# A change to a kernel

A Trainium2 kernel in raw Bass. Each change is traced through the code before it is run; then its result is given, and at the end why.

## The inputs

The reference program's inputs, by name, type and shape:

~~~text
x: float32 [8, 112, 512]
ctx_2048: float32 [8, 375, 512]
L0_xattn_q_w: float32 [512, 512]
L0_xattn_q_b: float32 [512]
L0_xattn_k_w: float32 [512, 512]
L0_xattn_k_b: float32 [512]
L0_xattn_v_w: float32 [512, 512]
L0_xattn_v_b: float32 [512]
L0_xattn_k_img_w: float32 [512, 512]
L0_xattn_k_img_b: float32 [512]
L0_xattn_v_img_w: float32 [512, 512]
L0_xattn_v_img_b: float32 [512]
L0_xattn_o_w: float32 [512, 512]
L0_xattn_o_b: float32 [512]
L0_xattn_norm_q_w: float32 [512]
L0_xattn_norm_k_w: float32 [512]
L0_xattn_norm_k_img_w: float32 [512]
L0_ffn_W1: float32 [8, 512, 1024]
L0_ffn_b1: float32 [8, 1024]
L0_ffn_W2: float32 [8, 1024, 1024]
L0_ffn_b2: float32 [8, 1024]
L0_ffn_W3: float32 [8, 1024, 512]
L0_ffn_b3: float32 [8, 512]
L0_ffn_Wg: float32 [512, 8]
L0_ffn_bg: float32 [8]
~~~

## The kernel

This version passes the check below. Parts that the changes do not touch are left out, as marked.

~~~python
from contextlib import ExitStack
import concourse.bass as bass
from concourse import mybir
F32 = mybir.dt.float32
F32R = mybir.dt.float32r
U32 = mybir.dt.uint32
I32 = mybir.dt.int32
ALU = mybir.AluOpType
ACT = mybir.ActivationFunctionType
AX = mybir.AxisListType
P = 128
B, L, D = 8, 112, 512
NC = D // P
NH, HD = 16, 32
IMG, KEYS = 257, 375
TXT = KEYS - IMG
IMGE = IMG + 1
KT = 3
TAIL = KEYS - 2 * P
KP = KEYS + 1
TOK = L + KEYS
E, H = 8, 1024
T = B * L
BLOCK = 256
# ... lines 25 to 29 left out
V_QB, V_KB, V_KIB, V_VB, V_VIB, V_NQ, V_NK, V_NKI = range(8)
# ... lines 31 to 43 left out
LAG = 2
FIRST, LAST, DONE = 0, B - 1, B
# ... lines 46 to 62 stand in the diff
    with ExitStack() as ctx:
        def sb(name, shape, dt=F32):
            return ctx.enter_context(nc.sbuf_tensor(name, shape, dt))
        def psum(name, shape):
            return ctx.enter_context(nc.psum_tensor(name, shape, F32))
        def sem(name):
            return ctx.enter_context(nc.semaphore(name))
        slots_d = nc.dram_tensor("slots_d", ((MAX_BLOCKS + 1) * BLOCK, D), F32).ap()
        xn2_d = nc.dram_tensor("xn2_d", (B, L, D), F32).ap()
        x1_d = nc.dram_tensor("x1_d", (B, L, D), F32).ap()
        vlast_d = nc.dram_tensor("vlast_d", (B, D), F32).ap()
# ... lines 74 to 80 stand in the diff
        a2 = sb("a2", [P, 2, NC, L], F32R)
        ident, ones = sb("ident", [P, P]), sb("ones", [P, P])
        upper, iota = sb("upper", [P, P]), sb("iota", [P, P])
        vec = sb("vec", [P, 8, NC])
        vbias, nq = sb("vbias", [P, NC]), sb("nq", [P, NC])
        obr = sb("obr", [P, D])
        wgs, bgr = sb("wgs", [P, NC, E]), sb("bgr", [P, E])
        b12s = sb("b12s", [P, E, 16])
        pidx, lneps, mhalf = sb("pidx", [P, 1]), sb("lneps", [P, 1]), sb("mhalf", [P, 4])
# ... lines 90 to 96 stand in the diff
        off = [0]
        def part(n):
            off[0] += n
            return scr[:, off[0] - n:off[0]]
        kn, vn = [None, None], [None, None]
        for i in (1, 0):
            even_at = off[0]
            kn[i] = part(NC * KP).rearrange("p (c k) -> p c k", c=NC)
            vn[i] = part(KT * D).rearrange("p (t d) -> p t d", t=KT)
        cr = part(NC * KEYS).rearrange("p (c k) -> p c k", c=NC)
        sq = part(NC * TOK).rearrange("p (c k) -> p c k", c=NC)
# ... lines 108 to 118 stand in the diff
        assert off[0] <= 14304
        lg = scr[:, 14304:14368].rearrange("p (b e) -> p b e", b=B)
        xt = xr[:, 0:NC * L].rearrange("p (c q) -> p c q", c=NC)
# ... lines 122 to 125 left out
        halves = c2[:, :].rearrange("p (i n) -> p i n", i=2)
        cH, cL = ((halves[:, i, 0:NC * IMGE].rearrange("p (c k) -> p c k", c=NC),
# ... lines 128 to 136 left out
        multiples, count = scr[:, 1200:1200 + FULL], scr[:, 1208:1208 + E]
        nblk, ends, base = scr[:, 840:848], scr[:, 848:856], scr[:, 856:864]
        slotf = scr[:, 864:880].rearrange("p (c b) -> p c b", c=2)
        cmpb = scr[:, 896:896 + 16 * E].rearrange("p (j e) -> p j e", e=E)
        ebf = scr[:, 1024:1040]
# ... lines 142 to 148 stand in the diff
        back = scr[:, off[0]:off[0] + 6 * D].rearrange("p (b d) -> p b d", b=6)
        rows_n = [back[:, i, :] for i in range(6)] + [xb, x1]
# ... lines 151 to 159 left out
        xTL = c2[:, 1024:2048].rearrange("p (c n) -> p c n", c=NC)
        b3s = xn
# ... lines 162 to 187 stand in the diff
        def taken(eng, name, b):
# ... lines 189 to 210 stand in the diff
            for i, m in enumerate(ORDER):
                if i >= 2:
                    sp.wait_ge(S["wh_done"], i - 1)
                    sp.wait_ge(S["wl_done"], i - 1)
                sp.dma_start(raw_w[i % 2], wT[m]).then_inc(wraw_in[i % 2], 16)
                if i == 0:
                    sp.dma_start(cr, ctxT[0]).then_inc(S["c_in"], 16)
                if i == 1:
# ... lines 219 to 231 stand in the diff
                    for r in range(0, ROWS, B):
                        n = min(B, ROWS - r)
                        sp.dma_start(by_partition[:, r:r + n, :], xr[:, :].unsqueeze(1).to_broadcast([P, n, D])).then_inc(S["zero_stored"], 16)
# ... lines 235 to 243 stand in the diff
                    sp.wait_ge(S["k_done"], NC * B)
                    for pc in range(3):
# ... lines 246 to 252 stand in the diff
                        sp.dma_start(back[0:L], xn2_d[0:6].rearrange("b l d -> l b d")).then_inc(S["rows_in"], 16)
# ... lines 254 to 275 stand in the diff
                    sp.wait_ge(S["eh_done"], pc - 3)
# ... lines 277 to 296 left out
                    sp.sem_inc(S["held"], 1)
            for slot in range(3):
                sp.wait_ge(raw_in[slot], 16 * 2 * (used + 1))
                sp.sem_inc(S["held"], 1)
# ... lines 301 to 303 left out
                sp.sem_inc(S["held"], 1)
            sp.sem_inc(S["experts_over"], 1)
# ... lines 306 to 311 left out
            sp.sem_inc(S["held"], 1)
            sp.wait_ge(S["b3_in"], 16 * (used + 1))
            sp.sem_inc(S["held"], 1)
            sp.wait_ge(S["out_done"], 16 * B)
        @block.gpsimd
        def _(pool):
# ... lines 318 to 327 left out
            pool.wait_ge(S["consts"], 1)
            def rstd(b_count, mv, ve, rs, tag):
                pool.wait_ge(S[tag + "_mv"], b_count)
# ... lines 331 to 371 stand in the diff
            for c in range(2):
# ... lines 373 to 383 left out
        def _(act):
# ... lines 385 to 393 left out
            def stage(name, b, p):
# ... lines 395 to 410 left out
                if name in ("qt", "kt"):
                    rows = L if name == "qt" else TXT
                    act.wait_ge(tile_ready[bank], cnt + 1)
                    act.activation(xn[0:rows, :], tiles[0:rows, bank, :], ACT.Copy).then_inc(tile_free[bank], 1)
                if name in ("k0", "k1", "k2", "k3"):
                    act.wait_ge(tile_ready[bank], cnt + 1)
                    c = int(name[1])
# ... lines 418 to 452 stand in the diff
            def body(b, p):
                for h in range(NH):
                    if h == 9 and has_tail(b):
                        act.wait_ge(S["gate_in"], b)
                        act.activation(xt, pvb[:, 0:NC * L].rearrange("p (c q) -> p c q", c=NC), ACT.Copy).then_inc(S["xt_done"], 1)
                    if h == 14 and has_prep(b):
                        split_queries(b + 1, 1 - p)
# ... lines 460 to 476 stand in the diff
                        split_ctx(act, b + 2, 0)
# ... lines 478 to 483 stand in the diff
                        for pc in range(3):
                            convert(0, pc)
                    if fixed(b, -1) and h == 15:
# ... lines 487 to 493 stand in the diff
                act.wait_ge(S["xT_ready"], j + 1)
                act.activation(xTH, xTb[:, :, :].rearrange("p b (c n) -> p (b c) n", n=BLOCK), ACT.Copy).then_inc(S["xTh_done"], 1)
            act.sem_inc(S["gel_done"], 4)
# ... lines 497 to 518 left out
                            split_input(j + 1)
# ... lines 520 to 531 stand in the diff
            dve.tensor_scalar(nq[:, :], vec[:, V_NQ, :], float(HD) ** -0.5, None, ALU.mult).then_inc(S["nq_done"], 1)
# ... lines 533 to 539 stand in the diff
                dve.sem_inc(S["aggr"], 1)
# ... lines 541 to 546 left out
                dve.tensor_tensor(wL(ORDER[i]), raw_w[i % 2], wH(ORDER[i]).bitcast(F32), ALU.subtract).then_inc(S["wl_done"], 1)
# ... lines 548 to 550 left out
            dve.wait_ge(S["x_in"], 16)
            ln_stats(1, xb, st1, mv1, "ln1")
            split_weights(1)
# ... lines 554 to 563 stand in the diff
                bank, cnt = tile_use(name, b)
                tile = tiles[:, bank, :]
                if name in ("v0", "v1", "v2", "qt", "kt", "k0", "k1", "k2", "k3"):
                    return
                if name == "o":
                    dve.wait_ge(tile_ready[bank], cnt + 1)
                    dve.wait_ge(S["xr_ob"], b)
# ... lines 571 to 583 stand in the diff
                    dve.tensor_tensor(xs2[:, 1, :, :], tile[:, 0:NC * L].rearrange("p (c q) -> p c q", c=NC),
                                      xs2[:, 0, :, :].bitcast(F32), ALU.subtract).then_inc(tile_free[bank], 1)
# ... lines 586 to 595 left out
            def split_keys_low(b, p, c):
                dve.wait_ge(S["kh_done"], NC * b + c + 1)
                dve.tensor_tensor(kL[:, c % 2, :], kn[p][:, c, :], kH[:, c % 2, :].bitcast(F32), ALU.subtract).then_inc(S["kl_done"], 1)
# ... lines 599 to 620 stand in the diff
            def body(b, p):
                for h in range(NH):
# ... lines 623 to 627 left out
                    if h == 12 and has_prep(b):
                        dve.wait_ge(S["squares"], (NC + 2) * (b + 2))
# ... lines 630 to 659 stand in the diff
                        ln_stats(b + 2, xb, st1, mv1, "ln1")
                    if h == 3 and has_prep(b) and not fixed(b, -1):
# ... lines 662 to 672 left out
                        dve.tensor_tensor(sq[:, 0, :], sq[:, 0, :], sq[:, 2, :], ALU.add).then_inc(S["sum_a"], 1)
# ... lines 674 to 676 left out
                    if h == 15 and has_tail(b) and not fixed(b, DONE):
                        dve.wait_ge(S["rows_stored"], 16 * b)
                    if fixed(b, DONE) and h in (2, 3, 8):
# ... lines 680 to 690 stand in the diff
                ins.then_inc(S["route"], 1)
                dve.wait_ge(S["route"], steps[0])
# ... lines 693 to 707 left out
            for b in range(B):
                last = dve.max_index(topi[0:L, b, :], top[0:L, b, :], gw[0:L, b, :])
# ... lines 710 to 713 left out
            number = bc(iota[0:L, 0:E].unsqueeze(1), full)
            dve.tensor_tensor(sel1[0:L], bc(tif[0:L, :, 0:1], full), number, ALU.is_equal)
# ... lines 716 to 722 stand in the diff
            after(dve.tensor_tensor(upto, notbelow, bc(nblk.unsqueeze(1), [P, E, E]), ALU.mult))
            after(dve.tensor_reduce(ends, upto, AX.X, ALU.add))
# ... lines 725 to 772 left out
        def _(pe):
            def three(out, wh, wl, xh, xl, start, stop):
                pe.matmul(out, wh, xh, start=start, stop=False)
                pe.matmul(out, wh, xl, start=False, stop=False)
                return pe.matmul(out, wl, xh, start=False, stop=stop)
            def stage(name, lo, hi, b, p):
# ... lines 779 to 814 left out
                elif name[0] == "v":
# ... lines 816 to 818 left out
                    for c in range(lo, hi):
# ... lines 820 to 822 left out
                        mm = pe.matmul(tile[0:rows, :], cl, wh[:, c, :], start=False, stop=(c == NC - 1))
                elif name == "ms":
                    pe.wait_ge(S["sum_b"], n + 1)
# ... lines 826 to 879 stand in the diff
                    elif has_heads(b):
# ... lines 881 to 885 left out
                    for name, lo, hi in FILL[h]:
                        if has(name, b):
                            if fixed(b, FIRST) and (name, lo) == ("v2", 0):
                                pe.wait_ge(S["wl_done"], 5)
                            if fixed(b, -1) and lo == 0 and name in ("qt", "kt", "v0"):
                                pe.wait_ge(S["wl_done"], 2 + ("qt", "kt", "v0").index(name))
# ... lines 892 to 904 stand in the diff
                    if h == 0 and fixed(b, FIRST):
                        pe.wait_ge(S["small_in"], 64)
                    if h == 5 and fixed(b, FIRST):
                        pe.wait_ge(S["wl_done"], 6)
                if fixed(b, -1):
                    pe.wait_ge(S["xll"], 1)
                    wh, wl = wv(WVI)
                    for c in range(NC):
                        pe.matmul(pvb[0:B, :], xl2[:, 0, c, :], wh[:, c, :], start=(c == 0), stop=False)
                        pe.matmul(pvb[0:B, :], xl2[:, 0, c, :], wl[:, c, :], start=False, stop=False)
# ... lines 915 to 928 stand in the diff
                pe.wait_ge(S["xTl_done"], j)
                for c in range(NC):
                    for t in range(2):
                        mm = pe.transpose(xTb[:, c // 2, (c % 2) * BLOCK + t * P:(c % 2) * BLOCK + (t + 1) * P],
# ... lines 933 to 1010 left out
~~~

## The check

Each version is built for the chip and then run in the instruction-level simulator with its race detector on. The run must end, and the outputs must be finite and agree with the reference within bounds. A version can fail by a data race, a semaphore race, a deadlock, NaN or inf, wrong values, a read of memory that it has not written, or a refusal by the build. The simulator fills memory that was never written with NaN and refuses most reads of bytes that still belong to an earlier tile.

## Change 1, to the kernel above

~~~diff
--- before.py
+++ after.py
@@ -46,17 +46,17 @@
 def tile_use(name, b):
     i = SLOT[name]
     before_o = i - (i > SLOT["o"])
-    if isinstance(b, int) and b < FIRST:
+    if b < FIRST:
         g = before_o - 1
-    elif isinstance(b, int) and b == FIRST:
+    elif b == FIRST:
         g = len(SLOT) - 2 + before_o
-    elif isinstance(b, int) and b >= LAST:
+    elif b >= LAST:
         g = 15 * LAST + 12 + {"v2": 0, "o": b - LAST + 1}[name]
     else:
-        return i % 3, 5 * b + 4 + i // 3
-    return g % 3, g // 3
+        g = 15 * b + 12 + i
+    return g % 2, g // 2
 FULL = -(-T // BLOCK)
-PARTS = (slice(0, IMGE), slice(2 * P, KEYS))
+PARTS = (slice(0, IMGE), slice(IMG, KEYS))
 ROWS = (MAX_BLOCKS + 1) * BLOCK // P
 ZERO_STORES = -(-ROWS // B)
 def cross_attention_moe(nc, x, ctxT, ctx_last, wT, vecs, o_b, wg, bg, experts, b12, b3, out):
@@ -74,7 +74,7 @@
         w2 = sb("w2", [P, 12 * PIECE], F32R)
         c2 = sb("c2", [P, 2 * NC * (IMGE + TAIL)], F32R)
         scr = sb("scr", [P, 14368])
-        kq = sb("kq", [P, 4 * KP + 2 * NC * L + 4 * 4 * L], F32R)
+        kq = sb("kq", [P, 4 * KP + 2 * NC * L], F32R)
         xb, xn, xr, x1 = sb("xb", [P, D]), sb("xn", [P, D]), sb("xr", [P, D]), sb("x1", [P, D])
         xs2 = sb("xs2", [P, 2, NC, L], F32R)
         qn = sb("qn", [P, 2, NC, L])
@@ -90,7 +90,11 @@
         st1, mv1, ve1, rs1 = sb("st1", [P, 6]), sb("mv1", [P, 2]), sb("ve1", [P, 1]), sb("rs1", [P, 1])
         st2, mv2, ve2, rs2 = sb("st2", [P, 6]), sb("mv2", [P, 2]), sb("ve2", [P, 1]), sb("rs2", [P, 1])
         msb, rr = sb("msb", [P, 4]), sb("rr", [P, 4])
-        nmax, sums, rsum = sb("nmax", [P, 4, 2]), sb("sums", [P, 4, 2]), sb("rsum", [P, 4, 2])
+        nmax, sums = sb("nmax", [P, 2, 4, 2]), sb("sums", [P, 2, 2, 4])
+        vx = sb("vx", [P, 2, D])
+        rx = sb("rx", [P, 2, 4, HD])
+        rbc, pvn, af = sb("rbc", [P, 2 * L]), sb("pvn", [P, 2 * L]), sb("af", [P, L])
+        rms = sb("rms", [P, TOK])
         xlT = sb("xlT", [P, NC, B])
         xl2 = sb("xl2", [P, 2, NC, B], F32R)
         vlast = x1[0:B, :]
@@ -108,11 +112,8 @@
         kH = kq[:, 0:2 * KP].rearrange("p (c k) -> p c k", c=2)
         kL = kq[:, 2 * KP:4 * KP].rearrange("p (c k) -> p c k", c=2)
         qH, qL = (kq[:, 4 * KP + i * NC * L:4 * KP + (i + 1) * NC * L].rearrange("p (c q) -> p c q", c=NC) for i in range(2))
-        qz_at = 4 * KP + 2 * NC * L
-        qzH, qzL = (kq[:, qz_at + i * 8 * L:qz_at + (i + 1) * 8 * L].rearrange("p (c j q) -> p c j q", c=2, j=4) for i in range(2))
         sqf = sq.rearrange("p c k -> p (c k)")
         ssum = sqf[:, 0:512]
-        diag = sqf[:, 2 * TOK:2 * TOK + 512]
         probs_at = off[0]
         probs = part(4 * KT * P).rearrange("p (s k) -> p s k", s=4)
         probT = part(8 * KT * L).rearrange("p (s t q) -> p s t q", s=8, t=KT)
@@ -142,7 +143,6 @@
         topi = sb("topi", [P, B, E], U32)
         slotu = sb("slotu", [P, 2, B], U32)
         topw = sb("topw", [P, 2, B])
-        rows_of = sb("rows_of", [P, 4])
         ebi = sb("ebi", [1, 16], I32)
         off[0] = even_at
         raw = [part(PIECE) for _ in range(4)]
@@ -162,26 +162,26 @@
         rows_y = [scr[:, even_at + i * D:even_at + (i + 1) * D] for i in range(12)] + [xs[:, 0, :], xs[:, 1, :]] + [
             gel[:, 2 * i:2 * i + 2, :].rearrange("p s n -> p (s n)") for i in range(2)]
         rows_x = [scr[:, i * D:(i + 1) * D] for i in range(5)] + [ys[:, 0, :], ys[:, 1, :], xb]
-        tiles = psum("tiles", [P, 3, 512])
-        scores = psum("scores", [P, 2, 512])
-        ptb = psum("ptb", [P, 2, 512])
+        tiles = psum("tiles", [P, 2, 512])
+        scores = psum("scores", [P, 4, 512])
+        ptb = psum("ptb", [P, 512])
         pvb = psum("pvb", [P, 512])
-        hid = [tiles[:, 0, :], tiles[:, 1, :], tiles[:, 2, :], pvb[:, :]]
-        xTb = scores
-        yb = ptb
+        hid = [tiles[:, 0, :], tiles[:, 1, :], ptb[:, :], pvb[:, :]]
+        xTb = scores[:, 0:2, :]
+        yb = scores[:, 2:4, :]
         S = {n: sem(n) for n in (
-            "vec_in", "small_in", "aggr", "rows_done", "held", "experts_over", "wh_done", "wl_done", "xl_in", "xlh", "xll", "consts", "zeroed", "zero_stored",
+            "vec_in", "small_in", "aggr", "held", "experts_over", "wh_done", "wl_done", "xl_in", "xlh", "xll", "consts", "zeroed", "zero_stored",
             "vbias_done", "nq_done", "vlast_mm", "vlast_sb", "vlast_out",
             "x_in", "c_in", "ch_done", "cl_done", "xr_in", "xr_ob", "ln1_stats", "ln1_mv", "ln1_var", "ln1_rstd", "xn_done",
             "ln2_stats", "ln2_mv", "ln2_var", "ln2_rstd", "xh_done",
-            "squares", "sum_a", "sum_b", "r_done", "diag_done", "q_done", "k_done", "qz_done", "qh_done", "ql_done", "kh_done", "kl_done", "rows_stored", "rows_in",
-            "vrow_in", "s_ready", "max_done", "exp_done", "rsum_done", "p_ready", "t_ready", "pt_done",
-            "pv_ready", "ah_done", "al_done", "x1_stored",
+            "squares", "sum_a", "sum_b", "r_done", "rms_done", "q_done", "k_done", "qh_done", "ql_done", "kh_done", "kl_done", "rows_stored", "rows_in",
+            "vrow_in", "s_ready", "max_done", "exp_done", "rsum_done", "t_ready", "pt_done",
+            "pv_ready", "rb_done", "pv_read", "a_done", "cleared", "ah_done", "al_done", "x1_stored",
             "xg_done", "gate_in", "lg_done", "xt_done", "gate_ready", "route", "g_exp", "rank_ready", "slotu_done", "slots_done", "scattered", "b3_in",
             "eh_done", "el_done", "y_piece", "hid_ready", "gel_done", "hh_done", "hl_done",
             "xs_in", "xT_ready", "xTh_done", "xTl_done", "y_sb", "y_out", "x1_in", "fin_a", "fin_b", "out_done")}
-        tile_ready = [sem(f"tile_ready{i}") for i in range(3)]
-        tile_free = [sem(f"tile_free{i}") for i in range(3)]
+        tile_ready = [sem(f"tile_ready{i}") for i in range(2)]
+        tile_free = [sem(f"tile_free{i}") for i in range(2)]
         wraw_in = [sem(f"wraw_in{i}") for i in range(2)]
         raw_in = [sem(f"raw_in{i}") for i in range(4)]
         fin_in = [sem(f"fin_in{i}") for i in range(B)]
@@ -189,22 +189,18 @@
             bank, cnt = tile_use(name, b)
             eng.wait_ge(tile_free[bank], cnt + 1)
         block = ctx.enter_context(nc.Block())
-        def bodies(eng, body):
-            body(-1, 1)
-            body(FIRST, 0)
-            with eng.Fori(0, (B - 2) // 2) as i:
-                body(2 * i + 1, 1)
-                body(2 * i + 2, 0)
-            body(LAST, 1)
-            body(DONE, 0)
-        fixed = lambda b, v: isinstance(b, int) and b == v
+        def bodies(body):
+            for b in range(-1, DONE + 1):
+                body(b, b % 2)
+        fixed = lambda b, v: b == v
         has_prep = lambda b: not (fixed(b, LAST) or fixed(b, DONE))
         has_tail = lambda b: not (fixed(b, -1) or fixed(b, FIRST))
         has_heads = lambda b: not (fixed(b, -1) or fixed(b, DONE))
         has = lambda name, b: {"o": has_tail, "v2": has_heads}.get(name, has_prep)(b)
+        c_part = lambda halves: (halves[0], halves[1][:, :, 1:TAIL])
         def split_ctx(act, n, i):
             act.wait_ge(S["c_in"], 16 * n)
-            act.activation(cH[i], cr[:, :, PARTS[i]], ACT.Copy).then_inc(S["ch_done"], 1)
+            act.activation(c_part(cH)[i], cr[:, :, PARTS[i]], ACT.Copy).then_inc(S["ch_done"], 1)
         @block.sync
         def _(sp):
             sp.dma_start(vec[:, :, :], vecs).then_inc(S["vec_in"], 16)
@@ -219,13 +215,17 @@
                     sp.dma_start(xb[0:L, :], x[0]).then_inc(S["x_in"], 16)
                     sp.dma_start(xlT[:, :, :], ctx_last).then_inc(S["xl_in"], 16)
             def body(b, p):
+                if has_heads(b):
+                    if b > 1:
+                        sp.wait_ge(S["pv_ready"], NC * (b - 1))
+                    sp.dma_start(vx[0:1, p, :], vlast_d[b:b + 1, :]).then_inc(S["vrow_in"], 16)
                 if has_prep(b):
-                    if not isinstance(b, int) or b < LAST - 1:
+                    if b < LAST - 1:
                         sp.wait_ge(S["ch_done"], 2 * (b + 2))
                         sp.wait_ge(S["cl_done"], 2 * (b + 2))
-                        sp.dma_start(cr, ctxT[bass.ds(b + 2, 1)].rearrange("a p c k -> (a p) c k")).then_inc(S["c_in"], 16)
+                        sp.dma_start(cr, ctxT[b + 2]).then_inc(S["c_in"], 16)
                         sp.wait_ge(S["xn_done"], b + 2)
-                        sp.dma_start(xb[0:L, :], x[bass.ds(b + 2, 1)].rearrange("a p d -> (a p) d")).then_inc(S["x_in"], 16)
+                        sp.dma_start(xb[0:L, :], x[b + 2]).then_inc(S["x_in"], 16)
                 if fixed(b, -1):
                     sp.wait_ge(S["zeroed"], 1)
                     by_partition = slots_d.rearrange("(p r) d -> p r d", p=P)
@@ -235,9 +235,7 @@
                     sp.wait_ge(S["vlast_sb"], 1)
                     sp.dma_start(vlast_d, vlast).then_inc(S["vlast_out"], 16)
                     sp.wait_ge(S["vlast_out"], 16)
-                if has_heads(b):
-                    taken(sp, "v2", b)
-                    sp.dma_start(vn[p][0:1, KT - 1, :], vlast_d[bass.ds(b, 1), :]).then_inc(S["vrow_in"], 16)
+                    sp.wait_ge(S["cleared"], 1)
                 if fixed(b, LAST):
                     sp.wait_ge(S["pv_ready"], NC * LAST)
                     sp.wait_ge(S["cl_done"], 2 * B)
@@ -246,7 +244,7 @@
                         sp.dma_start(raw[pc], experts[0, pc]).then_inc(raw_in[pc], 16)
                 if has_tail(b):
                     taken(sp, "o", b)
-                    sp.dma_start(x1_d[bass.ds(b - 1, 1)].rearrange("a p d -> (a p) d"), x1[0:L, :]).then_inc(S["x1_stored"], 16)
+                    sp.dma_start(x1_d[b - 1], x1[0:L, :]).then_inc(S["x1_stored"], 16)
                     if fixed(b, DONE):
                         sp.wait_ge(S["pv_ready"], NC * B)
                         sp.wait_ge(S["rows_stored"], 16 * LAST)
@@ -254,22 +252,14 @@
                         sp.dma_start(xb[0:L, :], xn2_d[6]).then_inc(S["rows_in"], 16)
                     else:
                         sp.wait_ge(S["xg_done"], b)
-                        sp.dma_start(xn2_d[bass.ds(b - 1, 1)].rearrange("a p d -> (a p) d"), x1[0:L, :]).then_inc(S["rows_stored"], 16)
+                        sp.dma_start(xn2_d[b - 1], x1[0:L, :]).then_inc(S["rows_stored"], 16)
                 if has_heads(b):
                     if has_tail(b):
                         sp.wait_ge(S["gate_ready"], b)
                     if fixed(b, FIRST):
                         sp.wait_ge(S["zero_stored"], 16 * ZERO_STORES)
-                    sp.dma_start(xr[0:L, :], x[bass.ds(b, 1)].rearrange("a p d -> (a p) d")).then_inc(S["xr_in"], 16)
-            body(-1, 1)
-            body(FIRST, 0)
-            with sp.Fori(0, (B - 2) // 2 - 1) as i:
-                body(2 * i + 1, 1)
-                body(2 * i + 2, 0)
-            body(LAST - 2, 1)
-            body(LAST - 1, 0)
-            body(LAST, 1)
-            body(DONE, 0)
+                    sp.dma_start(xr[0:L, :], x[b]).then_inc(S["xr_in"], 16)
+            bodies(body)
             sp.wait_ge(S["pv_ready"], NC * B)
             for pc in range(3, PIECES):
                 if pc >= 4:
@@ -331,41 +321,20 @@
                 pool.tensor_tensor(ve[0:L, :], mv[0:L, 1:2], lneps[0:L, :], ALU.add).then_inc(S[tag + "_var"], 1)
                 pool.wait_ge(S[tag + "_var"], b_count)
                 pool.tensor_tensor(rs[0:L, :], ve[0:L, :], mhalf[0:L, 0:1], ALU.pow).then_inc(S[tag + "_rstd"], 1)
-            def head_queries(b, p, c):
-                if not (fixed(b, 0) and c < 2):
-                    pool.wait_ge(S["s_ready"], NH * b + 4 * (c - 1))
-                for dst, src, ready in ((qzH, qH, "qh_done"), (qzL, qL, "ql_done")):
-                    pool.wait_ge(S[ready], b + 1)
-                    last = pool.tensor_tensor(dst[:, c % 2, :, :], src[:, c:c + 1, :].bitcast(F32).to_broadcast([P, 4, L]),
-                                              rows_of[:, :].unsqueeze(2).to_broadcast([P, 4, L]), ALU.mult)
-                last.then_inc(S["qz_done"], 1)
             def body(b, p):
-                if has_heads(b):
-                    head_queries(b, p, 1)
                 if has_prep(b):
                     rstd(b + 2, mv1, ve1, rs1, "ln1")
-                if has_heads(b):
-                    head_queries(b, p, 2)
                 if has_tail(b):
                     rstd(b, mv2, ve2, rs2, "ln2")
-                if has_heads(b):
-                    head_queries(b, p, 3)
                 if has_prep(b):
-                    n = b + 1
                     taken(pool, "ms", b)
                     pool.tensor_tensor(rr[:, :], msb[:, :], mhalf[:, :], ALU.pow).then_inc(S["r_done"], 1)
-                    pool.wait_ge(S["r_done"], n + 1)
-                    if fixed(b, -1):
-                        pool.wait_ge(S["nq_done"], 3)
-                    pool.tensor_tensor(diag.rearrange("p (t n) -> p t n", t=4), ident[:, :].unsqueeze(1).to_broadcast([P, 4, P]),
-                                       rr[:, :].unsqueeze(2).to_broadcast([P, 4, P]), ALU.mult).then_inc(S["diag_done"], 1)
-                    head_queries(b + 1, 1 - p, 0)
                 if has_heads(b):
                     if fixed(b, FIRST):
                         pool.wait_ge(S["small_in"], 64)
                     pool.wait_ge(S["xr_in"], 16 * (b + 1))
                     pool.tensor_tensor(xr[0:L, :], xr[0:L, :], obr[0:L, :], ALU.add).then_inc(S["xr_ob"], 1)
-            bodies(pool, body)
+            bodies(body)
             pool.wait_ge(S["slotu_done"], 1)
             pool.wait_ge(S["zero_stored"], 16 * ZERO_STORES)
             pool.wait_ge(S["rows_in"], 32)
@@ -418,35 +387,47 @@
                     bias = vec[:, V_KIB, c:c + 1]
                     act.activation(sq[:, c, L:L + IMG], tiles[:, bank, 0:IMG], ACT.Square, bias=bias).then_inc(S["squares"], 1)
                     act.activation(kn[1 - p][:, c, 0:IMG], tiles[:, bank, 0:IMG], ACT.Identity, bias=bias).then_inc(tile_free[bank], 1)
+                if name == "rb":
+                    act.wait_ge(tile_ready[bank], cnt + 1)
+                    if not fixed(b, -1):
+                        act.wait_ge(S["k_done"], NC * (b + 1))
+                    act.activation(rms[:, :], tiles[:, bank, 0:TOK], ACT.Copy).then_inc(tile_free[bank], 1)
                 if name == "kx":
                     taken(act, "kx", b)
                     act.activation(sq[:, :, L + IMG:TOK], kn[1 - p][:, :, IMG:KEYS], ACT.Square).then_inc(S["squares"], 1)
             def split_keys(b, p, c):
                 act.wait_ge(S["k_done"], NC * b + c + 1)
                 if not (fixed(b, 0) and c < 2):
-                    act.wait_ge(S["s_ready"], NH * b + 4 * (c - 1))
+                    act.wait_ge(S["s_ready"], NC * b + c - 1)
                 act.activation(kH[:, c % 2, :], kn[p][:, c, :], ACT.Copy).then_inc(S["kh_done"], 1)
             def split_queries(b, p):
                 act.wait_ge(S["q_done"], b + 1)
                 if not fixed(b, 0):
-                    act.wait_ge(S["qz_done"], NC * b)
+                    act.wait_ge(S["s_ready"], NC * b)
                 act.activation(qH, qn[:, p, :, :], ACT.Copy).then_inc(S["qh_done"], 1)
             def weigh(b, p, h):
-                s = h % 4
-                act.wait_ge(S["max_done"], NH * b + h + 1)
-                act.activation(probs[0:L, s, 0:IMG], scores[0:L, h % 2, 0:IMG], ACT.Exp,
-                               bias=nmax[0:L, s, 0:1], accum_out=sums[0:L, s, 0:1])
-                act.activation(probs[0:L, s, IMG:KEYS], scores[0:L, h % 2, IMG:KEYS], ACT.Exp,
-                               bias=nmax[0:L, s, 1:2], accum_out=sums[0:L, s, 1:2]).then_inc(S["exp_done"], 1)
+                s, g = h % 4, (h // 4) % 2
+                act.wait_ge(S["max_done"], (NH * b + h) // 2 + 1)
+                if not (fixed(b, 0) and h < 4):
+                    act.wait_ge(S["t_ready"], NH * b + h - 3)
+                if not (fixed(b, 0) and h < 8):
+                    act.wait_ge(S["rsum_done"], NC * b + h // 4 - 1)
+                act.activation(probs[0:L, s, 0:IMG], scores[0:L, s, 0:IMG], ACT.Exp,
+                               bias=nmax[0:L, g, s, 0:1], accum_out=sums[0:L, g, 0, s:s + 1])
+                act.activation(probs[0:L, s, IMG:KEYS], scores[0:L, s, IMG:KEYS], ACT.Exp,
+                               bias=nmax[0:L, g, s, 1:2], accum_out=sums[0:L, g, 1, s:s + 1]).then_inc(S["exp_done"], 1)
             def take_transposed(b, h):
                 act.wait_ge(S["t_ready"], NH * b + h + 1)
                 if not (fixed(b, 0) and h < 8):
                     act.wait_ge(S["pv_ready"], NC * b + h // 4 - 1)
-                act.activation(probT[:, h % 8, :, :], ptb[:, h % 2, 0:KT * L].rearrange("p (t q) -> p t q", t=KT),
+                act.activation(probT[:, h % 8, :, :], ptb[:, 0:KT * L].rearrange("p (t q) -> p t q", t=KT),
                                ACT.Copy).then_inc(S["pt_done"], 1)
-            def take_attended(b, g):
+            def take_sums(b, g):
                 act.wait_ge(S["pv_ready"], NC * b + g + 1)
-                act.activation(a2[:, 0, g, :], pvb[:, 0:L], ACT.Identity, bias=vbias[:, g:g + 1]).then_inc(S["ah_done"], 1)
+                act.activation(rbc[:, :], pvb[:, 2 * L:4 * L], ACT.Copy).then_inc(S["rb_done"], 1)
+            def attended_high(b, g):
+                act.wait_ge(S["a_done"], NC * b + g + 1)
+                act.activation(a2[:, 0, g, :], af[:, :], ACT.Copy).then_inc(S["ah_done"], 1)
             def convert(use, slot):
                 act.wait_ge(raw_in[slot], 16 * (use + 1))
                 act.activation(EH[slot], raw[slot], ACT.Copy).then_inc(S["eh_done"], 1)
@@ -460,17 +441,21 @@
                         split_keys(b + 1, 1 - p, 0)
                     if fixed(b, -1) and h in WEIGHTS_AT:
                         split_weights(WEIGHTS_AT[h])
-                    if h == 2 and has_tail(b):
-                        take_attended(b - 1, 3)
-                    if has_heads(b):
+                    if h % 4 and has_heads(b):
                         weigh(b, p, h)
                     if h < LAG:
                         if has_tail(b):
                             take_transposed(b - 1, NH - LAG + h)
                     elif has_heads(b):
                         take_transposed(b, h - LAG)
+                    if h == 2 and has_tail(b):
+                        take_sums(b - 1, 3)
+                    if h == 3 and has_tail(b):
+                        attended_high(b - 1, 3)
                     if h in (6, 10, 14) and has_heads(b):
-                        take_attended(b, (h - 6) // 4)
+                        take_sums(b, (h - 6) // 4)
+                    if h in (7, 11, 15) and has_heads(b):
+                        attended_high(b, (h - 7) // 4)
                     if h in KEYS_HIGH_AT and has_heads(b):
                         split_keys(b, p, KEYS_HIGH_AT[h])
                     if h == 0 and has_prep(b) and not fixed(b, -1):
@@ -478,6 +463,8 @@
                     for name in STAGE_AT[h]:
                         if has(name, b):
                             stage(name, b, p)
+                    if h % 4 == 0 and has_heads(b):
+                        weigh(b, p, h)
                     if h == 2 and has_prep(b) and not fixed(b, -1):
                         split_ctx(act, b + 2, 1)
                     if fixed(b, DONE) and h == 3:
@@ -487,7 +474,7 @@
                         act.wait_ge(S["vlast_mm"], 1)
                         act.activation(vlast, pvb[0:B, :], ACT.Copy).then_inc(S["vlast_sb"], 1)
                         act.wait_ge(S["vbias_done"], 1)
-            bodies(act, body)
+            bodies(body)
             act.wait_ge(S["route"], 3)
             act.activation(ex[0:L], lg[0:L], ACT.Exp).then_inc(S["g_exp"], 1)
             def split_input(j):
@@ -520,12 +507,11 @@
         @block.vector
         def _(dve):
             dve.wait_ge(S["consts"], 1)
-            dve.memset(rows_of[:, :], 0.0).then_inc(S["rows_done"], 1)
-            dve.wait_ge(S["rows_done"], 1)
+            dve.memset(vx[:, :, :], 0.0).then_inc(S["cleared"], 1)
+            for half in (cH, cL):
+                dve.memset(half[1][:, :, 0:1].bitcast(F32), 0.0)
             for i in range(2):
                 dve.memset(kn[i][:, :, KEYS:KP], 0.0)
-            for j in range(4):
-                dve.memset(rows_of[HD * j:HD * j + HD, j:j + 1], 1.0)
             dve.tensor_scalar(ident[:, :], iota[:, :], pidx[:, 0:1], None, ALU.is_equal).then_inc(S["nq_done"], 1)
             dve.tensor_scalar(upper[:, :], iota[:, :], pidx[:, 0:1], None, ALU.is_gt).then_inc(S["nq_done"], 1)
             dve.wait_ge(S["vec_in"], 16)
@@ -533,7 +519,7 @@
             dve.tensor_tensor(vbias[:, :], vec[:, V_VB, :], vec[:, V_VIB, :], ALU.add).then_inc(S["vbias_done"], 1)
             def split_ctx_low(n, i):
                 dve.wait_ge(S["ch_done"], 2 * n - 1 + i)
-                dve.tensor_tensor(cL[i], cr[:, :, PARTS[i]], cH[i].bitcast(F32), ALU.subtract).then_inc(S["cl_done"], 1)
+                dve.tensor_tensor(c_part(cL)[i], cr[:, :, PARTS[i]], c_part(cH)[i].bitcast(F32), ALU.subtract).then_inc(S["cl_done"], 1)
             def ln_stats(count, src, st, mv, tag):
                 dve.bn_stats(st[0:L, :], src[0:L, :]).then_inc(S[tag + "_stats"], 1)
                 dve.wait_ge(S[tag + "_stats"], count)
@@ -554,10 +540,10 @@
             ln_apply(1, xn[0:L, :], xb, mv1, rs1, "ln1", "xn_done")
             dve.wait_ge(S["xlh"], 1)
             dve.tensor_tensor(xl2[:, 1, :, :], xlT[:, :, :], xl2[:, 0, :, :].bitcast(F32), ALU.subtract).then_inc(S["xll"], 1)
-            def normalise_keys(tile, p, c):
+            def normalise_keys(p, c):
                 k = kn[p][:, c, :]
-                dve.scalar_tensor_tensor(k[:, 0:IMG], k[:, 0:IMG], vec[:, V_NKI, c:c + 1], tile[:, L:L + IMG], ALU.mult, ALU.mult)
-                dve.scalar_tensor_tensor(k[:, IMG:KEYS], k[:, IMG:KEYS], vec[:, V_NK, c:c + 1], tile[:, L + IMG:TOK],
+                dve.scalar_tensor_tensor(k[:, 0:IMG], k[:, 0:IMG], vec[:, V_NKI, c:c + 1], rms[:, L:L + IMG], ALU.mult, ALU.mult)
+                dve.scalar_tensor_tensor(k[:, IMG:KEYS], k[:, IMG:KEYS], vec[:, V_NK, c:c + 1], rms[:, L + IMG:TOK],
                                          ALU.mult, ALU.mult).then_inc(S["k_done"], 1)
             def stage(name, b, p):
                 n = b + 1
@@ -571,13 +557,13 @@
                     dve.tensor_tensor(x1[0:L, :], tile[0:L, :], xr[0:L, :], ALU.add).then_inc(tile_free[bank], 1)
                     return
                 if name == "rb":
-                    dve.wait_ge(tile_ready[bank], cnt + 1)
+                    taken(dve, "rb", b)
                     taken(dve, "k3", b)
                     for c in range(NC):
                         q = qn[:, 1 - p, c, :]
-                        last = dve.scalar_tensor_tensor(q, q, nq[:, c:c + 1], tile[:, 0:L], ALU.mult, ALU.mult)
+                        last = dve.scalar_tensor_tensor(q, q, nq[:, c:c + 1], rms[:, 0:L], ALU.mult, ALU.mult)
                     last.then_inc(S["q_done"], 1)
-                    normalise_keys(tile, 1 - p, 0)
+                    normalise_keys(1 - p, 0)
                     return
                 if name == "xT":
                     dve.wait_ge(S["xh_done"], n + 1)
@@ -599,22 +585,24 @@
             def split_queries_low(b, p):
                 dve.wait_ge(S["qh_done"], b + 1)
                 dve.tensor_tensor(qL, qn[:, p, :, :], qH.bitcast(F32), ALU.subtract).then_inc(S["ql_done"], 1)
-            def maxima(b, h):
-                dve.wait_ge(S["s_ready"], NH * b + h + 1)
-                dve.tensor_reduce(nmax[0:L, h % 4, 0:1], scores[0:L, h % 2, 0:IMG], AX.X, ALU.max, negate=True)
-                dve.tensor_reduce(nmax[0:L, h % 4, 1:2], scores[0:L, h % 2, IMG:KEYS], AX.X, ALU.max, negate=True).then_inc(S["max_done"], 1)
-            def normalise(b, h):
-                s = h % 4
-                dve.wait_ge(S["exp_done"], NH * b + h + 1)
-                dve.reciprocal(rsum[0:L, s, :], sums[0:L, s, :]).then_inc(S["rsum_done"], 1)
-                dve.wait_ge(S["rsum_done"], NH * b + h + 1)
-                dve.tensor_scalar(probs[0:L, s, 0:IMG], probs[0:L, s, 0:IMG], rsum[0:L, s, 0:1], None, ALU.mult)
-                dve.tensor_scalar(probs[0:L, s, IMG:KEYS], probs[0:L, s, IMG:KEYS], rsum[0:L, s, 1:2], None,
-                                  ALU.mult).then_inc(S["p_ready"], 1)
+            def maxima(b, g, i):
+                dve.wait_ge(S["s_ready"], NC * b + g + 1)
+                of = nmax[0:L, g % 2, 2 * i:2 * i + 2, :]
+                dve.tensor_reduce(of[:, :, 0], scores[0:L, 2 * i:2 * i + 2, 0:IMG], AX.X, ALU.max, negate=True)
+                dve.tensor_reduce(of[:, :, 1], scores[0:L, 2 * i:2 * i + 2, IMG:KEYS], AX.X, ALU.max, negate=True).then_inc(S["max_done"], 1)
+            def invert_sums(b, g):
+                dve.wait_ge(S["exp_done"], NH * b + 4 * g + 4)
+                if not (fixed(b, 0) and g < 1):
+                    dve.wait_ge(S["pv_ready"], NC * b + g)
+                dve.reciprocal(rx[0:L], sums[0:L, g % 2, :, :].unsqueeze(3).to_broadcast([L, 2, 4, HD])).then_inc(S["rsum_done"], 1)
+            def attended(b, g):
+                dve.wait_ge(S["rb_done"], NC * b + g + 1)
+                dve.tensor_tensor(pvn[:, :], pvb[:, 0:2 * L], rbc[:, :], ALU.mult).then_inc(S["pv_read"], 1)
+                dve.wait_ge(S["pv_read"], NC * b + g + 1)
+                dve.scalar_tensor_tensor(af[:, :], pvn[:, 0:L], vbias[:, g:g + 1], pvn[:, L:2 * L], ALU.add, ALU.add).then_inc(S["a_done"], 1)
             def attended_low(b, g):
                 dve.wait_ge(S["ah_done"], NC * b + g + 1)
-                dve.scalar_tensor_tensor(a2[:, 1, g, :], pvb[:, 0:L], vbias[:, g:g + 1], a2[:, 0, g, :].bitcast(F32),
-                                         ALU.add, ALU.subtract).then_inc(S["al_done"], 1)
+                dve.tensor_tensor(a2[:, 1, g, :], af[:, :], a2[:, 0, g, :].bitcast(F32), ALU.subtract).then_inc(S["al_done"], 1)
             def convert(q, slot):
                 dve.wait_ge(S["eh_done"], q + 1)
                 dve.tensor_tensor(EL[slot], raw[slot], EH[slot].bitcast(F32), ALU.subtract).then_inc(S["el_done"], 1)
@@ -630,30 +618,30 @@
                         dve.tensor_tensor(sq[:, 1, :], sq[:, 1, :], sq[:, 3, :], ALU.add).then_inc(S["sum_a"], 1)
                         dve.wait_ge(S["sum_a"], 2 * (b + 2))
                         dve.tensor_tensor(sq[:, 0, :], sq[:, 0, :], sq[:, 1, :], ALU.add).then_inc(S["sum_b"], 1)
-                    if has_heads(b):
-                        maxima(b, h)
-                    if h == 0:
-                        if has_tail(b):
-                            normalise(b - 1, NH - 1)
-                    elif has_heads(b):
-                        normalise(b, h - 1)
+                    if h % 4 == 0 and has_heads(b):
+                        maxima(b, h // 4, 0)
+                        maxima(b, h // 4, 1)
+                    if h == 1 and has_tail(b):
+                        invert_sums(b - 1, 3)
+                    if h in (5, 9, 13) and has_heads(b):
+                        invert_sums(b, (h - 5) // 4)
                     if h == 14 and has_prep(b):
                         split_queries_low(b + 1, 1 - p)
                         split_keys_low(b + 1, 1 - p, 0)
                     if h in (6, 10, 14) and has_heads(b):
-                        attended_low(b, (h - 6) // 4)
+                        attended(b, (h - 6) // 4)
+                    if h in (7, 11, 15) and has_heads(b):
+                        attended_low(b, (h - 7) // 4)
                     if h in KEYS_AT and (has_prep if h > 1 else has_heads)(b):
                         c, step = KEYS_AT[h]
-                        bank = tile_use("rb", b + step)[0]
-                        normalise_keys(tiles[:, bank, :], p if step else 1 - p, c)
-                        if c == NC - 1:
-                            dve.wait_ge(S["k_done"], NC * (b + 1))
-                            dve.sem_inc(tile_free[bank], 1)
+                        normalise_keys(p if step else 1 - p, c)
                     if h in KEYS_LOW_AT and has_heads(b):
                         split_keys_low(b, p, KEYS_LOW_AT[h])
                     if h in (1, 3) and has_prep(b) and not fixed(b, -1):
                         split_ctx_low(b + 2, h // 2)
                     if h == 2 and has_tail(b):
+                        attended(b - 1, 3)
+                    if h == 3 and has_tail(b):
                         attended_low(b - 1, 3)
                     if h == 2 and has_prep(b) and not fixed(b, -1):
                         dve.wait_ge(S["x_in"], 16 * (b + 2))
@@ -680,11 +668,10 @@
                         convert((2, 3, 8).index(h), (2, 3, 8).index(h))
                     if h == 12 and has_tail(b):
                         dve.wait_ge(S["gate_ready"], b)
-                        dst = lg[0:L, b - 1:b, :] if fixed(b, LAST) or fixed(b, DONE) else lg[0:L, bass.ds(b - 1, 1), :]
-                        dve.tensor_tensor(dst, pvb[0:L, 0:E].unsqueeze(1), bgr[0:L, :].unsqueeze(1), ALU.add).then_inc(S["lg_done"], 1)
+                        dve.tensor_tensor(lg[0:L, b - 1:b, :], pvb[0:L, 0:E].unsqueeze(1), bgr[0:L, :].unsqueeze(1), ALU.add).then_inc(S["lg_done"], 1)
                     if h == 0 and fixed(b, FIRST):
                         dve.wait_ge(S["small_in"], 64)
-            bodies(dve, body)
+            bodies(body)
             steps = [0]
             def after(ins):
                 steps[0] += 1
@@ -716,7 +703,7 @@
             after(dve.tensor_tensor(sel2[0:L], bc(tif[0:L, :, 1:2], full), number, ALU.is_equal))
             after(dve.tensor_tensor(msk[0:L], sel1[0:L], sel2[0:L], ALU.add))
             dve.wait_ge(S["rank_ready"], 1)
-            after(dve.tensor_reduce(count, ptb[:, 0, 0:B * E].rearrange("p (b e) -> p e b", b=B), AX.X, ALU.add))
+            after(dve.tensor_reduce(count, ptb[:, 0:B * E].rearrange("p (b e) -> p e b", b=B), AX.X, ALU.add))
             after(dve.tensor_tensor(begun, bc(count.unsqueeze(2), [P, E, FULL]), bc(multiples.unsqueeze(1), [P, E, FULL]), ALU.is_gt))
             after(dve.tensor_reduce(nblk, begun, AX.X, ALU.add))
             after(dve.tensor_scalar(nblk[:, 0:1], nblk[:, 0:1], 1.0, None, ALU.max))
@@ -826,54 +813,60 @@
                     for t in range(4):
                         mm = pe.matmul(tile[:, t:t + 1], ssum[:, t * P:(t + 1) * P], ones[:, 0:1], start=True, stop=True)
                 elif name == "rb":
-                    pe.wait_ge(S["diag_done"], n + 1)
-                    mm = pe.matmul(tile[:, :], ones[:, :], diag, start=True, stop=True)
+                    pe.wait_ge(S["r_done"], n + 1)
+                    for t in range(4):
+                        mm = pe.transpose(tile[:, t * P:(t + 1) * P], rr[:, t:t + 1].to_broadcast([P, P]), ident[:, :])
                 elif name == "o":
-                    if lo == 0:
-                        pe.wait_ge(S["al_done"], NC * b)
                     wh, wl = wv(WO)
                     for c in range(lo, hi):
+                        pe.wait_ge(S["al_done"], NC * (b - 1) + c + 1)
                         pe.matmul(tile[0:L, :], a2[:, 0, c, :], wh[:, c, :], start=(c == 0), stop=False)
                         pe.matmul(tile[0:L, :], a2[:, 0, c, :], wl[:, c, :], start=False, stop=False)
                         mm = pe.matmul(tile[0:L, :], a2[:, 1, c, :], wh[:, c, :], start=False, stop=(c == NC - 1))
                 if hi == GROUPS[name]:
                     mm.then_inc(tile_ready[bank], 1)
-            def score(b, p, h):
-                if h % 4 == 0:
-                    pe.wait_ge(S["qz_done"], NC * b + h // 4 + 1)
-                    pe.wait_ge(S["kl_done"], NC * b + h // 4 + 1)
-                if not (fixed(b, 0) and h < 2):
-                    pe.wait_ge(S["exp_done"], NH * b + h - 1)
-                c = (h // 4) % 2
-                three(scores[0:L, h % 2, 0:KP], qzH[:, c, h % 4, :], qzL[:, c, h % 4, :], kH[:, c, :], kL[:, c, :], True, True).then_inc(S["s_ready"], 1)
+            def score(b, p, g):
+                pe.wait_ge(S["ql_done"], b + 1)
+                pe.wait_ge(S["kl_done"], NC * b + g + 1)
+                if not (fixed(b, 0) and g == 0):
+                    pe.wait_ge(S["exp_done"], NH * b + 4 * g)
+                for n, (q, k) in enumerate(((qH, kH), (qH, kL), (qL, kH))):
+                    for i in range(4):
+                        of = slice(HD * i, HD * i + HD)
+                        mm = pe.matmul(scores[0:L, i, 0:KP], q[of, g, :], k[of, g % 2, :], start=(n == 0), stop=(n == 2))
+                mm.then_inc(S["s_ready"], 1)
             def transpose(b, h):
-                pe.wait_ge(S["p_ready"], NH * b + h + 1)
-                if not (fixed(b, 0) and h < 2):
-                    pe.wait_ge(S["pt_done"], NH * b + h - 1)
+                pe.wait_ge(S["exp_done"], NH * b + h + 1)
+                if not (fixed(b, 0) and h < 1):
+                    pe.wait_ge(S["pt_done"], NH * b + h)
                 for t in range(KT):
-                    mm = pe.transpose(ptb[:, h % 2, t * L:(t + 1) * L], probs[0:L, h % 4, t * P:(t + 1) * P], ident[0:L, 0:L])
+                    mm = pe.transpose(ptb[:, t * L:(t + 1) * L], probs[0:L, h % 4, t * P:(t + 1) * P], ident[0:L, 0:L])
                 mm.then_inc(S["t_ready"], 1)
             def attend(b, p, g):
                 pe.wait_ge(S["pt_done"], NH * b + 4 * g + 4)
                 if g == 0:
                     pe.wait_ge(S["vrow_in"], 16 * (b + 1))
-                pe.wait_ge(S["al_done"], NC * b + g)
+                if not (fixed(b, 0) and g == 0):
+                    pe.wait_ge(S["pv_read"], NC * b + g)
                 if g in (1, 2) and has_tail(b):
                     pe.wait_ge(S[("xt_done", "lg_done")[g - 1]], b)
-                for t in range(KT):
-                    rows = P if t < 2 else TAIL
+                for n, (v, rows, t) in enumerate(((vn[p][:, 0, :], P, 0), (vn[p][:, 1, :], P, 1), (vx[:, p, :], TAIL, 2), (vn[p][:, 2, :], TAIL, 2))):
+                    to = slice(0, L) if n < 3 else slice(L, 2 * L)
                     for i in range(4):
                         h = 4 * g + i
-                        mm = pe.matmul(pvb[HD * i:HD * i + HD, 0:L], vn[p][0:rows, t, HD * h:HD * h + HD],
-                                       probT[0:rows, h % 8, t, :], start=(t == 0), stop=(t == KT - 1))
+                        pe.matmul(pvb[HD * i:HD * i + HD, to], v[0:rows, HD * h:HD * h + HD],
+                                  probT[0:rows, h % 8, t, :], start=(n in (0, 3)), stop=(n in (2, 3)))
+                pe.wait_ge(S["rsum_done"], NC * b + g + 1)
+                for i in range(2):
+                    mm = pe.transpose(pvb[:, (2 + i) * L:(3 + i) * L], rx[0:L, i].rearrange("p j d -> p (j d)"), ident[0:L, 0:L])
                 mm.then_inc(S["pv_ready"], 1)
             def body(b, p):
                 if fixed(b, -1):
                     pe.wait_ge(S["nq_done"], 3)
                     pe.wait_ge(S["wl_done"], 1)
                 for h in range(NH):
-                    if has_heads(b):
-                        score(b, p, h)
+                    if h % 4 == 0 and has_heads(b):
+                        score(b, p, h // 4)
                     if h < LAG:
                         if has_tail(b):
                             transpose(b - 1, NH - LAG + h)
@@ -892,13 +885,13 @@
                             stage(name, lo, hi, b, p)
                     if h == 8 and has_tail(b):
                         pe.wait_ge(S["xg_done"], b)
-                        pe.wait_ge(S["al_done"], NC * b + has_heads(b))
+                        pe.wait_ge(S["pv_read"], NC * b + has_heads(b))
                         for c in range(NC):
                             mm = pe.transpose(pvb[:, c * L:(c + 1) * L], x1[0:L, c * P:(c + 1) * P], ident[0:L, 0:L])
                         mm.then_inc(S["gate_in"], 1)
                     if h == 11 and has_tail(b):
                         pe.wait_ge(S["xt_done"], b)
-                        pe.wait_ge(S["al_done"], NC * b + 2 * has_heads(b))
+                        pe.wait_ge(S["pv_read"], NC * b + 2 * has_heads(b))
                         for c in range(NC):
                             mm = pe.matmul(pvb[0:L, 0:E], xt[:, c, :], wgs[:, c, :], start=(c == 0), stop=(c == NC - 1))
                         mm.then_inc(S["gate_ready"], 1)
@@ -915,14 +908,14 @@
                         mm = pe.matmul(pvb[0:B, :], xl2[:, 1, c, :], wh[:, c, :], start=False, stop=(c == NC - 1))
                     mm.then_inc(S["vlast_mm"], 1)
                     pe.wait_ge(S["vlast_sb"], 1)
-            bodies(pe, body)
+            bodies(body)
             pe.wait_ge(S["route"], 11)
             mask = msk[0:L].rearrange("p b e -> p (b e)")
             pe.matmul(scores[0:L, 1, 0:B * E], upper[0:L, 0:L], mask, start=True, stop=False)
             for b in range(B - 1):
                 pe.matmul(scores[0:L, 1, (b + 1) * E:B * E].rearrange("p (b e) -> p b e", e=E), ones[0:L, 0:L],
                           msk[0:L, b:b + 1, :].to_broadcast([L, B - 1 - b, E]), start=False, stop=(b == B - 2))
-            pe.matmul(ptb[:, 0, 0:B * E], ones[0:L, :], mask, start=True, stop=True).then_inc(S["rank_ready"], 1)
+            pe.matmul(ptb[:, 0:B * E], ones[0:L, :], mask, start=True, stop=True).then_inc(S["rank_ready"], 1)
             pe.wait_ge(S["slots_done"], 1)
             def turn(j):
                 pe.wait_ge(S["xs_in"], 16 * (j + 1))
~~~

### Trace

1. Hunks, in order.
   - `tile_use`: three-bank rotation becomes two-bank (`g % 2, g // 2`). `PARTS[1]` becomes keys 257..374.
   - SBUF: `kq` loses the qz buffers. New `vx`, `rx`, `rbc`, `pvn`, `af`, `rms`; `nmax` and `sums` are reshaped; `rsum`, `diag`, `rows_of` go.
   - PSUM: `tiles` 2 banks, `scores` 4, `ptb` 1, `pvb` 1; `xTb` and `yb` are views of `scores`.
   - Semaphores: qz, diag, p_ready, rows_done out; rms_done, rb_done, pv_read, a_done, cleared in.
   - Loops are unrolled. `c_part` targets columns 1:TAIL.
   - SP: the v-row DMA moves to the body's start, into `vx`, without `taken(sp, "v2", b)`.
   - Pool: `head_queries` and `diag` removed.
   - ACT: `rms` copy, `weigh` waits, `take_sums`, `attended_high`.
   - DVE: vx and c2 memsets, pairwise maxima, `invert_sums`, `attended`.
   - PE: row-tiled scores, transposed `rb`, two-range `attend`.

2. Space. PSUM is 2+4+1+1 = 8 banks. SBUF loses 3584 words (14336 B) in `kq` and gains about 4096+1024+896+896+448+1948 B plus small change, under the saving. Closed.

3. Does the tile numbering stay contiguous? With 15 slots, body -1 has 13 uses (no v2, no o): 0..12. FIRST gives 13 + before_o, 13..26. b=1 gives 27 + i. b=6 ends at 116. LAST: v2 117, o 118; DONE: o 119. No gap or repeat, so the numbers are sound if SLOT matches issue order; SLOT itself is left out.

4. Context tail. TAIL = 119, TXT = 118, so 1:119 takes keys 257..374. Column 0 is memset on DVE ahead of the first `cl_done`, so v2 row 0 of tile 2 is zero. `vx` row 0 carries the last image value, rows 1..118 are zeros. Image and text sums separate correctly.

5. Scores. Each head i reads partitions 32i..32i+31 and writes bank i of `scores`, so different row tiles use different banks, as the Trainium skill's PSUM page demands. `kH` slot reuse: `split_keys` for c waits `s_ready` NC*b+c-1, which is score c-2 done. `qH` waits `s_ready` NC*b. Score g waits `exp_done` NH*b+4g, which covers the maxima too through `max_done`. ACT on banks 0,1 beside DVE on banks 2,3 shares no bank: h=0,1 need max_done 1, h=2,3 need 2.

6. Softmax buffers. `sums` g%2 is rewritten after `rsum_done` of g-2: b=1, h=0 waits 4-1 = 3, which is group 2 of b=0. `probs` slot: h=4 waits t_ready 1. `rx` rewrite waits `pv_ready` of the previous group, whose last transpose read it. `nmax` g%2 follows `s_ready`, which follows all exps of g-1. All hold.

7. `attend`. Does the second `start` at n=3 destroy the image sum? It clears written bits over bank × quadrant, not data; the columns 0:L group ended at n=2, and nothing adds there again. The rx transposes write 2L:4L = 224..447, inside the bank. ACT reads for `rbc`, then `rb_done` admits DVE's read, then `pv_read` admits the next attend: no collision. `af` is rewritten only after `attended_low`, which waited `ah_done` for ACT's read, and after DVE's own wait on `pv_read` in the next `attended`, which covers `attended_low`'s read. `rms` is rewritten after `k_done` NC*(b+1), the last key group using it. `rb` gives out[i,j] = rr[j], as needed.

8. Deadlock around PE: attend(0,0) needs pt_done 4 and rsum_done 1. DVE's invert at h=5 needs exp_done 4, which follows maxima at h=0. No cycle appears in the printed lines.

9. The moved DMA: `sp.dma_start(vx[0:1, p, :], vlast_d[b:b + 1, :]).then_inc(S["vrow_in"], 16)`. Memory: for b=2 it waits `pv_ready` 4, attend(0,3) done, so slot 0 is free; b=0 and b=1 use different slots, and memset is ordered by `cleared`. Data is safe.

10. The semaphore: PE waits `vrow_in` ≥ 16*(b+1) in attend(b,0). Can DMA b+1 be in flight before that wait passes? Formerly `taken(sp, "v2", b)` put DMA b+1 behind v2 of body b+1, which PE issues after attend(b,0). That order is removed. For b ≥ 1, SP waits `gate_ready` b before ending body b; it comes from PE at h=11, after attend(b,0) has met its wait. So DMA 2 is behind DMA 1.

11. For b=0, `has_tail(0)` is false, so no `gate_ready`, `xg_done` or `taken o` wait. SP's waits between DMA 0 and DMA 1 are ch_done ≥ 4, cl_done ≥ 4, xn_done ≥ 2 and `zero_stored`. ch_done 4 comes from ACT body 0, h=2; cl_done 4 from DVE h=3; xn_done 2 from the layer norm around DVE h=3 (its apply is left out). The new guard `if b > 1` skips b=1.

12. Does any of these imply attend(0,0)'s wait? It needs pt_done 4, which is ACT at h=5 (`take_transposed(b, h - LAG)`), after the h=2 increment. In body 0, DVE by h=3 has waited directly on PE for score(0,0) only, in the printed lines, and through `ch_done` on ACT up to h=2. `zero_stored` counts other DMAs, issued before DMA 0, so it says nothing of DMA 0.

13. So DMA 0 and DMA 1 can both be adding to `vrow_in` while PE waits for 16. The Trainium skill's DMA page warns that a shared semaphore can reach the count with the later DMA's engine increments, before the first landed. DMA 0 is far earlier in time, so values would likely be right, but nothing orders DMA 1's increments after that wait. That is a wait which different increments can meet.

14. Weighing: buffers, banks, counts and values close. The remaining fault is `vrow_in` between b=0 and b=1, which does not depend on which DMA happens to land first once ordering is checked. The forecast is that the race detector reports a semaphore race there; the doubt is an ordering wait among the left-out lines near DVE h=3.

Verdict before the run: it fails with a semaphore race (chance of passing: 24 in 100).

### Result

The version failed with a semaphore race.

~~~text
SemaphoreRace: PE (I-4009) waits for semaphore $147 vrow_in >= 16, which can be met by SP (I-84) (incremented it to 16) and also by SP (I-92) (incremented it to 32): on hardware the wait may pass after either.
~~~

## Trying a fix

Steps 10 to 13 found this. PE's wait for `vrow_in` >= 16 stands in `attend(0, 0)`; SP I-84 is the row DMA of b=0, reaching 16, and I-92 that of b=1, reaching 32. The guard `if b > 1` leaves I-92 unordered after that wait.

~~~diff
--- before.py
+++ after.py
@@ -217,6 +217,6 @@
             def body(b, p):
                 if has_heads(b):
-                    if b > 1:
-                        sp.wait_ge(S["pv_ready"], NC * (b - 1))
+                    if b > 0:
+                        sp.wait_ge(S["pv_ready"], NC * (b - 1) + 1)
                     sp.dma_start(vx[0:1, p, :], vlast_d[b:b + 1, :]).then_inc(S["vrow_in"], 16)
                 if has_prep(b):
~~~

`pv_ready` reaches NC*(b-1)+1 only when `attend(b-1, 0)` ends, after its `vrow_in` wait, so every row DMA now follows the preceding wait. For b=1 the count is 1; from b=2 the count covers the old slot guard. The loads for PE's body 0 are already issued, so no cycle appears. A second fault hidden by this message, perhaps beside a left-out line, is the main risk. Chance of passing: 82 in 100.

The patched version passed the check.

The run confirms the cure, without a chip run: the b=1 row DMA now follows `attend(0, 0)`, and no second fault showed. The row load of b=1 gives up its chance to overlap the work before that attend ends. From b=2 the stronger count adds no order, since `gate_ready` b-1 already held SP past `attend(b-1, 0)`; a wait for b=1 alone beside the old guard would also do.

## Why change 1 failed

A wait on a count needs each later increment ordered after it, or after the increments it counted. By the Trainium skill's DMA page, two DMAs in flight on one semaphore can fill the count before the first has landed. Before the change, `taken(sp, "v2", b)` gave that order. On a chip a stale `vx` row is possible, though DMA 0 is issued far earlier; not run.

The trace in hindsight. Steps 10 to 13 decided it and hold: at b=0 no `gate_ready` wait holds SP, and the buffer guard skips b=1.

Step 2 is false in its SBUF count. `kq` loses `4 * 4 * L` = 1792 words (7168 B), not 3584 words (14336 B), and the gains it lists add up to 9308 B, which is over that saving, not under it. The build accepted the version all the same, so the slip did not touch the verdict.

Step 11's `xn_done` place and step 3's SLOT order rested on left-out lines. The result settles the doubt about a hidden ordering wait near DVE h=3: none orders the pair. The patched version passed with only the row DMA's guard changed.

To carry over. When a DMA on a counted semaphore is moved earlier and loses a wait, check on every trip, those that a guard skips included, that the next DMA's increment still follows the consumer's wait on the previous count, or the increments which that wait counted; a guard that protects the buffer need not protect the count.
